# A change to a kernel

A Trainium2 kernel in Tile for eight cores. Each change is traced through the code before it is run; then its result is given, and at the end why.

## The inputs

From the reference program:

~~~python
kernel_name = 'mk_macaron_d1_jaxref_r4_8cde1e'
~~~

The reference program's inputs, by name, type and shape, before any split over the cores:

~~~text
L0_attn_x: bfloat16 [2, 2048, 256]
L0_attn_in_proj_w: bfloat16 [1024, 256]
L0_attn_conv_w: bfloat16 [512, 4]
L0_attn_conv_b: bfloat16 [512]
L0_attn_x_proj_w: bfloat16 [96, 512]
L0_attn_dt_proj_w: bfloat16 [512, 64]
L0_attn_dt_proj_b: bfloat16 [512]
L0_attn_A_log: bfloat16 [512, 16]
L0_attn_D: bfloat16 [512]
L0_attn_out_proj_w: bfloat16 [256, 512]
L0_attn_c_fc_w: bfloat16 [512, 256]
L0_attn_c_proj_w: bfloat16 [256, 512]
L0_ffn_gate_w: bfloat16 [8, 256]
L0_ffn_gate_b: bfloat16 [8]
L0_ffn_W1: bfloat16 [8, 256, 1024]
L0_ffn_b1: bfloat16 [8, 1024]
L0_ffn_W2: bfloat16 [8, 1024, 256]
L0_ffn_b2: bfloat16 [8, 256]
~~~

## The kernel

This version passes the check below. Parts that the changes do not touch are left out, as marked.

~~~python
from contextlib import ExitStack, contextmanager
import concourse.bass as bass
import concourse.tile as tile
from concourse import mybir
from concourse.kernels.custom_comms.mesh import (
    tile_mesh_allgather_device,
    tile_mesh_alltoall_device,
    tile_mesh_reducescatter_device,
)
BF = mybir.dt.bfloat16
F32 = mybir.dt.float32
U32 = mybir.dt.uint32
I32 = mybir.dt.int32
I16 = mybir.dt.int16
ALU = mybir.AluOpType
# ... lines 16 to 21 stand in the diff
RMS_EPS = 1.1920928955078125e-07
def input_shard_spec():
    q = ("core_b", "hbm")
    a = ("core_a", "core_b", "hbm")
# ... lines 26 to 36 left out
class K:
    def __init__(self, tc, ins, outs, es):
        self.tc, self.nc, self.ins, self.out = tc, tc.nc, ins, outs[0]
        self.cst = es.enter_context(tc.sbuf_pool(name="cst", bufs=1))
        self.keep = es.enter_context(tc.sbuf_pool(name="keep", bufs=1))
        self.st = es.enter_context(tc.sbuf_pool(name="st", bufs=3))
        self.dr = es.enter_context(tc.tile_pool(name="dr", bufs=1, space=bass.MemoryType.DRAM))
        self.pa = es.enter_context(tc.psum_pool(name="pa", bufs=4))
        self.pb = es.enter_context(tc.psum_pool(name="pb", bufs=4))
# ... lines 46 to 48 left out
    def ps(self, shape, dt=F32, pool=None):
        self.nt += 1
        if pool is None:
            return self.pa.tile(shape, dt, name=f"psa{self.nt}", tag="a")
        return pool.tile(shape, dt, name=f"psb{self.nt}", tag="b")
    def setup(self):
        nc, ins, c = self.nc, self.ins, self.cst
# ... lines 56 to 58 left out
        self.xin = c.tile([128, 4, 256], BF, name="xin")
        first = []
        for h in range(2):
            first.append(nc.sync.dma_start(out=self.xin[:, 2 * h:2 * h + 2, :],
# ... lines 63 to 67 left out
        nc.scalar.dma_start(out=self.gb[:], in_=ins["L0_ffn_gate_b"][:].unsqueeze(0).to_broadcast([128, 8]))
# ... lines 69 to 91 left out
        self.h128 = c.tile([128, NH], I16, name="h128")
# ... lines 93 to 96 left out
        self.idb = c.tile([128, 128], BF, name="idb")
# ... lines 98 to 124 left out
        self.part = [self.dr.tile([4096, 256], BF, name=f"part{i}") for i in range(2)]
# ... lines 126 to 140 left out
    def warm(self, n):
        p = self.ps([128, 512], pool=self.pb)
        for i in range(n):
            self.nc.tensor.matmul(p[:], self.idb[:], self.zero[:, 0:512], start=(i == 0), stop=(i == n - 1))
    def load_mamba(self):
        nc, ins = self.nc, self.ins
# ... lines 147 to 149 left out
        self.in_order(d, *self.first)
        self.w_small = small = self.stg.tile([128, 4, 5], BF, name="small")
        self.w_own = own = self.stg.tile([128, 18], BF, name="own")
        with nc.allow_non_contiguous_dma("small vectors"):
            ld.dma_start(out=small[:, :, 0:4], in_=ins["L0_attn_conv_w"].rearrange("(k p) c -> p k c", p=128))
            ld.dma_start(out=small[:, :, 4:5], in_=ins["L0_attn_conv_b"].rearrange("(k p o) -> p k o", p=128, o=1))
            ld.dma_start(out=own[:, 0:16], in_=ins["L0_attn_A_log"][:, :])
            ld.dma_start(out=own[:, 16:17], in_=ins["L0_attn_dt_proj_b"][:].unsqueeze(1))
            ld.dma_start(out=own[:, 17:18], in_=ins["L0_attn_D"][:].unsqueeze(1))
# ... lines 159 to 168 left out
    def setup_mamba(self):
        nc, c = self.nc, self.cst
        win, _, _, xpw, dtw, wo, cf, cp = self.w_win,\
            self.w_small,\
            self.w_own,\
# ... lines 174 to 182 left out
        p = self.ps([128, 4, 96], BF)
        for m in range(4):
            nc.tensor.transpose(p[:, m, :], xpw[:, m * 128:(m + 1) * 128], self.idb[0:96, 0:96])
        for lo, hi, to in ((0, 64, 0), (80, 96, 64), (64, 80, 80)):
            nc.scalar.copy(self.xpT[:, :, to:to + hi - lo], p[:, :, lo:hi])
# ... lines 188 to 193 left out
                [wo[:, k, j * 128:(j + 1) * 128] for j in range(4) for k in range(2)], "v")
        self.tr(self.cpT[:].rearrange("p j (a b) -> p (j a) b", a=2),
                [cp[:, k, j * 128:(j + 1) * 128] for j in range(4) for k in range(2)], "s")
        self.tr(self.cfT[:].rearrange("p k (a b) -> p (k a) b", a=4),
# ... lines 198 to 215 stand in the diff
        for k in range(4):
            if m == 0:
# ... lines 218 to 224 stand in the diff
            self.tr(self.WkT[:, m].rearrange("p a b c -> p (a b) c"),
                    [self.wk4[m][:, k, h * 128:(h + 1) * 128] for k in range(4) for h in range(2)],
                    "s" if m % 2 else "v")
    def after(self, inst, *others):
        for o in others:
            self.tc.add_manual_dep(
                inst.ins, o.ins.name,
                mybir.DependencyInfo(mybir.DependencyClass.Sync, mybir.DependencyReason.DATA),
                reason="start order")
    def in_order(self, inst, *others):
        for o in others:
            self.tc.add_manual_dep(
                inst.ins, o.ins.name,
                mybir.DependencyInfo(mybir.DependencyClass.NoSync, mybir.DependencyReason.SCHED_ONLY),
                reason="issue order")
    def zero_part(self, li, *others):
        dv = self.part[li][:, :].rearrange("(p r) d -> p (r d)", p=128)
        self.zeroed[li] = [self.nc.sync.dma_start(out=dv[:, j * 1024:(j + 1) * 1024], in_=self.zero[:])
                           for j in range(8)]
        for j, d in enumerate(self.zeroed[li]):
            self.after(d, others[min(j, len(others) - 1)])
    def stats(self, x, name):
        nc = self.nc
        n = x.shape[1]
        st = self.st.tile([128, n, 6], F32, name=f"{name}_st", tag=f"bnst{n}")
        mv = self.st.tile([128, n, 2], F32, name=f"{name}_mv", tag=f"bnmv{n}")
        for k in range(n):
            nc.vector.bn_stats(st[:, k, :], x[:, k, :])
        for k in range(n):
            nc.vector.bn_aggr(mv[:, k, :], st[:, k, :])
        return mv
    def rsqrt(self, out, v):
        nc = self.nc
        nc.scalar.activation(out, v, AF.Ln)
        nc.scalar.activation(out, out, AF.Exp, scale=-0.5)
    @contextmanager
    def scope(self, name, **pools):
        old = {k: getattr(self, k, None) for k in pools}
        with ExitStack() as es:
            for k, n in pools.items():
                setattr(self, k, es.enter_context(self.tc.sbuf_pool(name=f"{name}_{k}", bufs=n, reuse_waits="tile")))
            yield
        for k, v in old.items():
            setattr(self, k, v)
# ... lines 269 to 288 left out
    def route_stats(self, li, h, x):
        nc = self.nc
        mv = self.stats(x[:, 2 * h:2 * h + 2], f"m{li}{h}")
# ... lines 292 to 295 left out
    def route_shift(self, li, h, mv, rs):
        nc = self.nc
        gs = self.st.tile([128, 2, 8], F32, name=f"gs{li}{h}", tag="gs")
        for t in range(2):
            nc.vector.tensor_scalar(gs[:, t, :], self.ngs[:], mv[:, t, 0:1], rs[:, t, :], ALU.mult, ALU.mult)
        nc.vector.tensor_tensor(gs[:], gs[:], self.gb[:].unsqueeze(1).to_broadcast([128, 2, 8]), ALU.add)
        return gs
    def route_norm(self, li, h, x, mv, rs, eng):
        xnb = self.keep.tile([128, 2, 256], BF, name=f"xnb{li}{h}", tag=f"xnb{h}")
        def step(k):
            eng.tensor_scalar(xnb[:, k, :], x[:, 2 * h + k, :], mv[:, k, 0:1], rs[:, k, :],
                              ALU.subtract, ALU.mult)
        return xnb, [lambda k=k: step(k) for k in range(2)]
    def route_pick(self, li, h, lp, rs, gs, fill=()):
        nc, st = self.nc, self.st
        fill = list(fill)
        lg = st.tile([128, 2, 8], F32, name=f"lg{li}{h}", tag="lg")
        for t in range(2):
            nc.vector.scalar_tensor_tensor(lg[:, t, :], lp[:, t, :], rs[:, t, :], gs[:, t, :], ALU.mult, ALU.add)
        srt = st.tile([128, 2, 8], F32, name=f"srt{li}{h}", tag="srt")
        idx = st.tile([128, 2, 8], U32, name=f"idx{li}{h}", tag="idx")
# ... lines 317 to 322 left out
        ex = st.tile([128, 2, 8], F32, name=f"ex{li}{h}", tag="ex")
        nc.vector.tensor_tensor(ex[:], srt[:], srt[:, :, 0:1].to_broadcast([128, 2, 8]), ALU.subtract)
        nc.scalar.activation(ex[:], ex[:], AF.Exp)
        ri = self.keep.tile([128, 2, 2], F32, name=f"si{li}{h}", tag=f"si{h}")
# ... lines 327 to 329 left out
        z = st.tile([128, 2, 1], F32, name=f"z{li}{h}", tag="z")
        nc.vector.reduce_sum(z[:], ex[:], axis=AX.X)
        nc.vector.reciprocal(z[:], z[:])
        rp = self.keep.tile([128, 2, 2], F32, name=f"sp{li}{h}", tag=f"sp{h}")
        nc.vector.tensor_tensor(rp[:], ex[:, :, 0:2], z[:].to_broadcast([128, 2, 2]), ALU.mult)
        return ri, rp
    def route_send(self, li, items):
        tc, xd = self.tc, self.xd[li]
        sends = [(self.ri[li][:, h], r[0][:].rearrange("p k c -> p (k c)"), "R p c -> S p R c") for h, r, _ in items]
        sends += [(self.rp[li][:, h], r[1][:].rearrange("p k c -> p (k c)"), "R p c -> S p R c") for h, r, _ in items]
        sends += [(xd[h * 2048:(h + 1) * 2048, :], xnb[:], "R p k d -> S (R k p) d") for h, _, xnb in items]
        n = len(sends)
        with tc.collective(replica_groups=G8, shared_outs=[o for o, _, _ in sends], sems=n) as cc:
            inc = [cc.remote_dma_broadcast_einops(o, i, remote_sem=cc.sems[j], repeat=r)
                   for j, (o, i, r) in enumerate(sends)]
# ... lines 345 to 359 stand in the diff
        riv, rpv = [t[:].rearrange("p h (b q) (k c) -> p b h (q k) c", b=2, c=2) for t in (self.ri[li], self.rp[li])]
        def by_token(t):
            return t.rearrange("p (b h g) -> p b h g", b=2, h=2)
        def small(name, dt=F32, two=True):
# ... lines 364 to 366 left out
        M = small("M", BF)
        for c in range(2):
            nc.vector.tensor_scalar(by_token(M[:, c, :]), riv[:, :, :, :, c], self.ecol[:], None, ALU.is_equal)
        Mv = M[:].rearrange("p c g -> p (c g)")
        ct = self.ps([128, 2, 64])
        nc.tensor.matmul(ct[:, 0, :], self.ones[:], Mv, start=True, stop=True)
        nc.tensor.matmul(ct[:, 1, :], self.U[:], Mv, start=True, stop=True)
        self.warm(6)
        inc = small("inc")
        for c in range(2):
            blocks = ct[:, 0, c * 32:(c + 1) * 32]
            nc.vector.tensor_tensor_scan(inc[:, c, :], self.ones[:, 0:32], blocks, float(c * CAP), ALU.mult, ALU.add)
        pos = small("pos")
        nc.vector.tensor_tensor(pos[:].rearrange("p c g -> p (c g)"), ct[:, 1, :],
                                inc[:].rearrange("p c g -> p (c g)"), ALU.add)
        keep = small("kept")
        for c in range(2):
            nc.vector.scalar_tensor_tensor(keep[:, c, :], pos[:, c, :], float((c + 1) * CAP), M[:, c, :],
                                           ALU.is_le, ALU.mult)
        pr = small("pr")
        for c in range(2):
            nc.gpsimd.tensor_tensor(by_token(pr[:, c, :]), rpv[:, :, :, :, c], by_token(keep[:, c, :]), ALU.mult)
        prob = small("prob", two=False)
        nc.gpsimd.tensor_tensor(prob[:], pr[:, 0, :], pr[:, 1, :], ALU.add)
        sl = small("sl")
        nc.vector.tensor_tensor(sl[:], pos[:], keep[:], ALU.mult)
        slot = small("slot", I16, two=False)
        nc.vector.scalar_tensor_tensor(slot[:], sl[:, 0, :], -1.0, sl[:, 1, :], ALU.add, ALU.add)
        hi = small("hi", I16, two=False)
        nc.vector.tensor_single_scalar(hi[:], slot[:], 32640, ALU.bitwise_and)
# ... lines 397 to 404 stand in the diff
            nc.scalar.activation(R[:, sj, 0, :], oh[:, sj], AF.Copy, scale=self.iop[:])
            nc.gpsimd.tensor_tensor(R[:, sj, 1, :], oh[:, sj], self.blk[:, sj].unsqueeze(2).to_broadcast([128, 16, NH]),
                                    ALU.mult)
            nc.gpsimd.tensor_tensor(R[:, sj, 2, :], oh[:, sj], prob[:, sj].unsqueeze(2).to_broadcast([128, 16, NH]),
                                    ALU.mult)
        if li == 0:
            self.scale_taps(3)
        inv = self.ps([128, 3, NH])
        for j in range(4):
            ohl = wk.tile([128, 128, 8], BF, name=f"ohl{li}{j}", tag=f"ohl{j}")
            nc.vector.tensor_tensor(ohl[:], lo[:, j * 8:(j + 1) * 8].unsqueeze(1).to_broadcast([128, 128, 8]),
                                    lon[:], ALU.is_equal)
            for g in range(8):
                nc.tensor.matmul(inv[:].rearrange("p a b -> p (a b)"), ohl[:, :, g],
# ... lines 419 to 425 stand in the diff
        nc.vector.scalar_tensor_tensor(tokf[:], sv[:, 1, :], 128.0, sv[:, 0, :], ALU.mult, ALU.add)
        gi = wk.tile([128, NH], U32, name=f"gi{li}", tag="gi")
        nc.vector.tensor_scalar(gi[:], tokf[:], -128.0, 0.0, ALU.add, ALU.max)
        emp = wk.tile([128, NH], F32, name=f"emp{li}", tag="emp")
        nc.vector.tensor_scalar(emp[:], tokf[:], 128.0, 16384.0, ALU.is_lt, ALU.mult)
        si = wk.tile([128, NH], U32, name=f"si{li}", tag="si")
        nc.vector.scalar_tensor_tensor(si[:], tokf[:], -128.0, emp[:], ALU.add, ALU.max)
        xg = wk.tile([128, NH, 256], BF, name=f"xg{li}", tag="xg")
        ga = [nc.gpsimd.indirect_dma_start(out=xg[:, h, :], out_offset=None, in_=xd[:, :],
# ... lines 435 to 442 stand in the diff
            XT = rot.tile([128, 2, 256], BF, name=f"XT{li}_{ch}", tag="XT")
            p = self.ps([128, 2, 2, 128], BF)
            for s in range(2):
                for k in range(2):
                    nc.tensor.transpose(p[:, k, s, :], xg[:, ch * 2 + s, k * 128:(k + 1) * 128], self.idb[:])
            nc.vector.tensor_copy(XT[:], p[:].rearrange("p k s c -> p k (s c)"))
            return XT
        def hidden(ch, XT):
            hm = rot.tile([128, 8, 256], BF, name=f"hm{li}_{ch}", tag="hm")
            for f in range(8):
                p = self.ps([128, 256], pool=self.pb)
# ... lines 454 to 458 left out
                else:
                    nc.vector.tensor_scalar(hm[:, f, :], p[:], self.b1[:, f:f + 1], 0.0, ALU.add, ALU.max)
            return hm
        def rows(ch, hm):
            for s in range(2):
                h = ch * 2 + s
                pb2 = rot.tile([128, 256], BF, name=f"pb2{li}_{h}", tag="pb2")
                nc.scalar.activation(pb2[:], self.b2[:], AF.Copy, scale=sv[:, 2, h:h + 1])
                p = self.ps([128, 256])
# ... lines 468 to 470 left out
                yb = rot.tile([128, 256], BF, name=f"yb{li}_{h}", tag="yb")
                nc.vector.scalar_tensor_tensor(yb[:], p[:], sv[:, 2, h:h + 1], pb2[:], ALU.mult, ALU.add)
                sc = nc.gpsimd.indirect_dma_start(out=part[:, :],
# ... lines 474 to 478 left out
                self.scat.append(sc)
        XT = turn(0)
        for ch in range(NH // 2):
            hm = hidden(ch, XT)
            if ch + 1 < NH // 2:
                XT = turn(ch + 1)
# ... lines 485 to 512 stand in the diff
        self.hal = wk.tile([128, 2, 9, 6], BF, name="hal")
        nc.gpsimd.memset(self.hal[:, :, 0, :], 0.0)
        self.dt = wk.tile([128, 2048], F32, name="dt")
        self.BT = wk.tile([128, 2, 8, 16], BF, name="BT")
        self.D = [[], []]
        self.dtuT = wk.tile([128, 2, 8, 128], BF, name="dtuT")
        self.us = [wk.tile([128, 8, 256], BF, name=f"us{h}") for h in range(2)]
        self.zs = [wk.tile([128, 4, 256], BF, name=f"zs{h}") for h in range(2)]
        self.ur = [wk.tile([128, 8, 256], BF, name=f"ur{h}") for h in range(2)]
        self.dl = [wk.tile([64, 8, 256], BF, name=f"dl{h}") for h in range(2)]
        self.Ba = [wk.tile([128, 8, 32], F32, name=f"Ba{h}") for h in range(2)]
        self.cd = [self.dr.tile([8, 16, 256], BF, name=f"cd{h}") for h in range(2)]
# ... lines 525 to 554 stand in the diff
                              self.ha[h][:].rearrange("p (b q) c -> p b q c", b=2))
        hv = self.hal[:].rearrange("p b n c -> p (b n) c")
        nc.vector.tensor_copy(self.xh[:, :, h, 0:3].unsqueeze(1),
                              hv[:, bass.ds((self.pid // 4) * 9 + (self.q + 4 * h), 1), :]
                              .rearrange("p o (k c) -> p o k c", k=2))
    def gates_mm(self, h, m2):
        nc, xh = self.nc, self.xh
        p = self.ps([128, 2, 256], pool=self.pb)
        for m in range(2):
            for k in range(2):
                nc.tensor.matmul(p[:, m, :], self.WzT[:, 2 * m2 + m, k, :], xh[:, k, h, 3:259],
# ... lines 566 to 569 left out
    def project(self, h):
        nc, xh, us = self.nc, self.xh, self.us[h]
        for m in range(4):
            p = self.ps([128, 256])
            for j in range(4):
                for k in range(2):
                    nc.tensor.matmul(p[:], self.WkT[:, m, j, k, :], xh[:, k, h, j:j + 256],
# ... lines 577 to 579 left out
    def send(self, h):
        nc, tc, wk = self.nc, self.tc, self.wk
        us = self.us[h]
        p = self.ps([80, 256])
        for m in range(4):
            nc.tensor.matmul(p[:], self.xpT[:, m, 0:80], us[:, m, :], start=(m == 0), stop=(m == 3))
        xl = wk.tile([80, 256], BF, name=f"xl{h}")
        nc.vector.tensor_copy(xl[:], p[:])
        p = self.ps([128, 2, 16])
        for t in range(2):
            for m in range(4):
                nc.tensor.matmul(p[:, t, :], us[:, m, t * 128:(t + 1) * 128], self.xpT[:, m, 80:96],
                                 start=(m == 0), stop=(m == 3))
        bt = wk.tile([128, 32], F32, name=f"bt{h}")
        nc.vector.tensor_copy(bt[:], p[:].rearrange("p t s -> p (t s)"))
        ur, dl, Ba, cd = self.ur[h], self.dl[h], self.Ba[h], self.cd[h]
        with tc.collective(replica_groups=G8, shared_outs=[ur[:], dl[:], Ba[:], cd[:, :, :]], sems=4) as cc:
            n = [cc.remote_dma_broadcast_einops(dl[:], xl[0:64, :], remote_sem=cc.sems[0], repeat="R p t -> S p R t"),
                 cc.remote_dma_broadcast_einops(Ba[:], bt[:], remote_sem=cc.sems[1], repeat="R p t -> S p R t"),
                 cc.remote_dma_broadcast_einops(ur[:], us[:], remote_sem=cc.sems[2], rearrange="R p S t -> S p R t"),
                 cc.remote_dma_broadcast_einops(cd[:, :, :], xl[64:80, :], remote_sem=cc.sems[3],
                                                repeat="R p t -> S R p t")]
            for i, o in enumerate((dl[:], Ba[:], ur[:], cd[:, :, :])):
                cc.wait_inc(cc.sems[i], n[i], acquire=[o])
    def steps_a(self, h):
        nc = self.nc
        b1k = self.b4 * 256
        dlf = self.dl[h][:].rearrange("p r t -> p (r t)")
        self.sp = []
        for t2 in range(2):
            p = self.ps([128, 512])
            nc.tensor.matmul(p[:], self.dtT[:, 0, :], dlf[:, bass.ds(b1k + t2 * 512, 512)], start=True, stop=True)
            m = self.rot2.tile([128, 512], F32, name=f"spm{h}{t2}", tag="spm")
            nc.vector.tensor_scalar(m[:], p[:], self.dt_b, 30.0, ALU.add, ALU.min)
# ... lines 614 to 620 stand in the diff
        dtu = []
        for t2 in range(2):
            sl = slice(h * 1024 + t2 * 512, h * 1024 + (t2 + 1) * 512)
            p, m = self.sp[t2]
            nc.vector.scalar_tensor_tensor(self.dt[:, sl], p[:], self.dt_b, m[:], ALU.add, ALU.max)
# ... lines 626 to 637 stand in the diff
            nc.gpsimd.tensor_copy(self.BT[:, h].rearrange("p (r k) s -> p r (k s)", r=4),
                                  self.Ba[h][:, bass.ds(self.b4, 4), :])
        D = self.wk.tile([128, 8, 4, 32], BF, name=f"D{h}{sg}")
        nc.gpsimd.tensor_tensor(D[:], self.m32[:].unsqueeze(1).unsqueeze(1).to_broadcast([128, 8, 4, 32]),
# ... lines 642 to 652 stand in the diff
        if i == 0:
            self.dB[gr] = self.rot2.tile([128, 4, 8, 4, 32], BF, name=f"dB{gr}", tag="dB")
        D = self.D[h][sg]
        p = self.ps([128, 4, 4, 32])
        for c in range(4):
            nc.tensor.matmul(p[:, c], self.dtuT[32 * j:32 * j + 32, h, cq * 4 + c, :],
                             D[32 * j:32 * j + 32, cq * 4 + c, :, :], start=True, stop=True,
                             tile_position=(32 * j, 0))
        o, src = self.dB[gr][:, :, cq * 4:cq * 4 + 4, j, :], p[:].rearrange("p c s t -> p s c t")
        if split and j % 2:
            nc.vector.tensor_copy(o, src)
        else:
            nc.scalar.copy(o, src)
    def load_C(self, gr):
        nc, h, sg = self.nc, gr // 4, gr % 4
        Cb = self.Cb[gr] = self.rot2.tile([128, 4, 1024], BF, name=f"Cb{gr}", tag="Cb")
        for s in range(4):
            nc.sync.dma_start(out=Cb[:, s].rearrange("p (r t) -> p r t", r=4),
                              in_=self.cd[h][bass.ds(self.b4, 4), 4 * sg + s, :].unsqueeze(0)
                              .to_broadcast([128, 4, 256]))
    def collect(self, n, halves=(0, 1)):
        nc, h, s = self.nc, n // 16, n % 16
        if s == 0:
            self.yp[h] = [self.ps([128, 512], pool=self.pb) for _ in range(2)]
        if s == 1:
            urf = self.ur[h][:].rearrange("p r t -> p (r t)")
            for t2 in range(2):
                nc.tensor.matmul(self.yp[h][t2][:], self.idD[:], urf[:, bass.ds(self.b4 * 256 + t2 * 512, 512)],
                                 start=False, stop=False)
        for t2 in halves:
            nc.tensor.matmul(self.yp[h][t2][:], self.idb[:], self.g[n][:, t2 * 512:(t2 + 1) * 512],
                             start=(s == 0), stop=(s == 15))
            if s == 15:
                for r in range(2):
                    (nc.vector.tensor_copy if h and r else nc.scalar.copy)(
                        self.ys[:, bass.ds(self.b4 + 2 * t2 + r, 1), :].rearrange("p r t -> p (r t)"),
                        self.yp[h][t2][:, r * 256:(r + 1) * 256])
        if s == 15 and 1 in halves:
            yr = self.yr[h] = self.wk.tile([128, 8, 256], BF, name=f"yr{h}", tag="yr")
            tile_mesh_alltoall_device(self.tc, yr[:], self.ys[:], replica_groups=G8)
    def scan(self, hooks):
        nc = self.nc
        for n in range(32):
            h, s, gr, si = n // 16, n % 16, n // 4, n % 4
            if si == 0 and gr < 7:
                self.load_C(gr + 1)
            if n + 1 < 32 and n + 1 not in self.dA:
                self.decay(n + 1)
            H = self.rot4.tile([128, 1024], BF, name=f"H{n}", tag="H")
            g = self.g[n] = self.rot4.tile([128, 1024], BF, name=f"g{n}", tag="g")
            b = self.dB[gr][:, si].rearrange("p c j t -> p (c j t)")
            init = self.hl[:, s:s + 1] if h else 0.0
            for t2 in range(2 if n == 31 else 1):
# ... lines 706 to 712 stand in the diff
            if h == 0:
                nc.gpsimd.tensor_copy(self.hl[:, s:s + 1], H[:, 1023:1024])
            if gr < 7:
                for i in ((0, 1, 2), (3, 4, 5), (6, 7), ())[si]:
                    self.inputs(gr + 1, i)
# ... lines 718 to 725 left out
    def back_gate(self, h):
        nc = self.nc
        yz = self.yz = self.wk.tile([128, 4, 256], BF, name=f"yz{h}", tag="yz")
        for t in range(2):
            sl = slice(t * 128, t * 128 + 128)
            nc.vector.tensor_tensor(yz[:, :, sl], self.yr[h][:, bass.ds(self.b4, 4), sl], self.zs[h][:, :, sl],
                                    ALU.mult)
    def pair(self, h, w, dt=F32):
        if h:
            return [self.ps([128, w], dt) for _ in range(2)]
        p = self.ps([128, 2, w], dt)
# ... lines 737 to 744 left out
    def back_turn(self, h, x2):
        nc, wk = self.nc, self.wk
        xb = wk.tile([128, 2, 256], BF, name=f"xb{h}", tag="xb")
        hT = self.hT = wk.tile([128, 2, 256], BF, name=f"hT{h}", tag="hT")
        for t in range(2):
            nc.vector.tensor_tensor(xb[:, t], x2[:, 2 * h + t], self.po[t][:], ALU.add)
        pT = self.pair(h, 256, BF)
        for t in range(2):
            for k in range(2):
                nc.tensor.transpose(pT[t][:, k * 128:(k + 1) * 128], xb[:, t, k * 128:(k + 1) * 128], self.idb[:])
# ... lines 755 to 757 left out
            else:
                nc.scalar.copy(o, src)
        for t in range(2):
            nc.vector.tensor_tensor(x2[:, 2 * h + t], x2[:, 2 * h + t], self.po[t][:], ALU.add)
    def back_stats(self, h, x1, x2):
        nc = self.nc
        x1, x2 = x1[:, 2 * h:2 * h + 2], x2[:, 2 * h:2 * h + 2]
        nc.gpsimd.tensor_tensor(x1, x1, x2, ALU.add)
        self.mvr = self.stats(x2, f"r{h}")
    def back_scale(self, h):
        nc, mv = self.nc, self.mvr
        ms = self.ms = self.st.tile([128, 2, 1], F32, name=f"rms{h}", tag="rms")
        nc.vector.tensor_tensor(ms[:], mv[:, :, 0:1], mv[:, :, 0:1], ALU.mult)
        nc.vector.scalar_tensor_tensor(ms[:], ms[:], RMS_EPS, mv[:, :, 1:2], ALU.add, ALU.add)
        nc.vector.reciprocal(ms[:], ms[:])
    def back_up(self, h, e2):
# ... lines 774 to 776 left out
        p = self.ps([128, 2, 256])
# ... lines 778 to 783 left out
        nc.vector.tensor_tensor(self.hd[:, 2 * e2:2 * e2 + 2, :], r[:], r[:], ALU.mult)
# ... lines 785 to 791 left out
    def back_add(self, h, x1):
        for t in range(2):
            x = x1[:, 2 * h + t]
            self.nc.vector.scalar_tensor_tensor(x, self.po[t][:], self.ms[:, t, :], x, ALU.mult, ALU.add)
    def run(self):
        nc, tc = self.nc, self.tc
        nc.scalar.preload_act_table_set("natural_log_exp_and_others")
        x1 = self.keep.tile([128, 4, 256], F32, name="x1")
        x2 = self.keep.tile([128, 4, 256], F32, name="x2")
        xo = self.keep.tile([128, 4, 256], BF, name="xo")
        E = mybir.EngineType
        with tc.manual_schedule(engines={E.PE, E.Activation, E.DVE}):
            self.setup()
            with self.scope("ld", stg=1, wk=1):
                self.load_mamba()
                x = self.xin
# ... lines 808 to 813 left out
                      self.route_pick(0, 1, lp[1], sv[1][1], gs[1], nm[0][1])]
                self.warm(8)
                for f in nm[1][1]:
# ... lines 817 to 843 stand in the diff
        for m2 in range(2):
            self.gates_mm(1, m2)
        self.send(0)
# ... lines 847 to 850 left out
        nc.scalar.preload_act_table_set("natural_log_exp_and_others")
        self.steps_a(0)
        self.send(1)
# ... lines 854 to 865 stand in the diff
            r["n"], fs = self.route_norm(1, 0, x1, *r["s"], nc.gpsimd)
            for f in fs:
                f()
        def shift():
            r["g"] = self.route_shift(1, 0, *r["s"])
        def turn():
            r["t"] = self.route_logits(1, 0, x1)
        def logits():
            r["l"] = self.route_mm(1, r["t"])
        def both(*fs):
            def f():
                for g in fs:
# ... lines 878 to 888 stand in the diff
            23: both(lambda: self.back_stats(0, x1, x2), lambda: self.back_scale(0)),
            24: lambda: self.back_up(0, 0),
            25: lambda: self.back_up(0, 1),
            26: lambda: self.back_down(0),
            27: lambda: self.back_add(0, x1),
            28: both(turn, stats),
            29: both(logits, shift),
        })
        self.warm(7)
# ... lines 898 to 900 left out
        self.back_turn(1, x2)
        self.back_stats(1, x1, x2)
# ... lines 903 to 906 left out
        self.back_add(1, x1)
        xT = self.route_logits(1, 1, x1)
        lp = self.route_mm(1, xT)
        self.warm(6)
        sv = self.route_stats(1, 1, x1)
        xnb, fs = self.route_norm(1, 1, x1, *sv, nc.gpsimd)
# ... lines 913 to 916 left out
    def gather_out(self, xo):
        nc, tc = self.nc, self.tc
        xa = [self.wk.tile([128, 8, 512], BF, name=f"xa{h}") for h in range(2)]
        with tc.collective(replica_groups=G8, shared_outs=[x[:] for x in xa], sems=2) as cc:
            inc = [cc.remote_dma_broadcast_einops(xa[h][:], xo[:, 2 * h:2 * h + 2, :].rearrange("p k d -> p (k d)"),
                                                  remote_sem=cc.sems[h], repeat="R p c -> S p R c") for h in range(2)]
            for h in range(2):
                cc.wait_inc(cc.sems[h], inc[h], acquire=[xa[h][:]])
        for h in range(2):
            for b in range(2):
                nc.sync.dma_start(
                    out=self.out[b, h * 1024:(h + 1) * 1024, :].rearrange("(q k p) d -> p (q k) d", p=128, k=2),
                    in_=xa[h][:, b * 4:(b + 1) * 4, :].rearrange("p q (k d) -> p (q k) d", k=2))
# ... lines 930 to 932 left out
~~~

## The check

Each version is built for the chip and then run in the instruction-level simulator with its race detector on. The run must end, and the outputs must be finite and agree with the reference within bounds. A version can fail by a data race, a semaphore race, a deadlock, NaN or inf, wrong values, a read of memory that it has not written, or a refusal by the build. The simulator fills memory that was never written with NaN and refuses most reads of bytes that still belong to an earlier tile. Tile gives a tile its slot at its first write; tiles of one tag take their slots in the order in which the code first writes them, while other ready work may be reordered; a deadlock over slots is found when the kernel is built.

## Change 1, to the kernel above

~~~diff
--- before.py
+++ after.py
@@ -16,6 +16,7 @@
 AF = mybir.ActivationFunctionType
 AX = mybir.AxisListType
 G8 = [list(range(8))]
+FRONT = [(0, 1), (0, 0), (1, 1), (1, 0)]
 CAP = 640
 NH = 10
 LN_EPS = 1e-5
@@ -198,18 +199,20 @@
                 [cf[:, j, k * 128:(k + 1) * 128] for k in range(2) for j in range(4)], "v")
     def scale_small(self):
         nc, c = self.nc, self.cst
-        small, own = self.w_small, self.w_own
+        small = self.w_small
         self.sm = c.tile([128, 4, 5], F32, name="sm")
         self.in_order(nc.gpsimd.tensor_copy(self.sm[:], small[:]), self.sent)
+        self.wk4 = {}
+    def scale_own(self):
+        nc, c = self.nc, self.cst
         so = c.tile([128, 18], F32, name="so")
-        self.in_order(nc.gpsimd.tensor_copy(so[:], own[:]), self.sent)
+        nc.gpsimd.tensor_copy(so[:], self.w_own[:])
         self.dt_b = so[:, 16:17]
         self.A = c.tile([128, 16], F32, name="A")
         nc.scalar.activation(self.A[:], so[:, 0:16], AF.Exp)
         nc.gpsimd.tensor_scalar(self.A[:], self.A[:], -1.0, None, ALU.mult)
         self.idD = c.tile([128, 128], BF, name="idD")
         nc.gpsimd.tensor_scalar(self.idD[:], self.idb[:], so[:, 17:18], None, ALU.mult)
-        self.wk4 = []
     def scale_taps(self, m):
         nc, win = self.nc, self.w_win
         w = self.stg.tile([128, 4, 256], BF, name=f"wk4_{m}")
@@ -218,7 +221,7 @@
                 nc.gpsimd.tensor_scalar(w[:, k, :], win[:, m, :], self.sm[:, m, k:k + 1], None, ALU.mult)
             else:
                 nc.scalar.activation(w[:, k, :], win[:, m, :], AF.Copy, scale=self.sm[:, m, k:k + 1])
-        self.wk4.append(w)
+        self.wk4[m] = w
     def setup_taps(self):
         self.WkT = self.cst.tile([128, 4, 4, 2, 128], BF, name="WkT")
         for m in range(4):
@@ -345,15 +348,6 @@
             self.sent = cc.last_trigger
             for j in range(n):
                 cc.wait_inc(cc.sems[j], inc[j], acquire=[sends[j][0]])
-    def experts(self, li, x, out, then=None):
-        with self.scope(f"moe{li}", ewk=1, erot=3):
-            self.expert_rows(li)
-            p = self.combine(li)
-            if then:
-                for i in range(2):
-                    self.residual(p, i, x, out)
-                then()
-        return p
     def expert_rows(self, li):
         nc, tc, wk, rot = self.nc, self.tc, self.ewk, self.erot
         xd = self.xd[li]
@@ -397,8 +391,8 @@
         lo = small("lo", I16, two=False)
         nc.vector.tensor_single_scalar(lo[:], slot[:], 127, ALU.bitwise_and)
         oh = wk.tile([128, 32, NH], BF, name=f"oh{li}", tag="oh")
-        nc.vector.tensor_tensor(oh[:], hi[:].unsqueeze(2).to_broadcast([128, 32, NH]),
-                                self.h128[:].unsqueeze(1).to_broadcast([128, 32, NH]), ALU.is_equal)
+        ohi = nc.vector.tensor_tensor(oh[:], hi[:].unsqueeze(2).to_broadcast([128, 32, NH]),
+                                      self.h128[:].unsqueeze(1).to_broadcast([128, 32, NH]), ALU.is_equal)
         R = wk.tile([128, 32, 3, NH], BF, name=f"R{li}", tag="R")
         for j in range(2):
             sj = slice(16 * j, 16 * j + 16)
@@ -419,7 +413,7 @@
                                  R[:, j * 8 + g].rearrange("p a b -> p (a b)"),
                                  start=(j + g == 0), stop=(j * 8 + g == 31))
         if li:
-            self.warm(8)
+            self.warm(16)
         sv = wk.tile([128, 3, NH], F32, name=f"sv{li}", tag="sv")
         nc.vector.tensor_copy(sv[:], inv[:])
         tokf = wk.tile([128, NH], F32, name=f"tokf{li}", tag="tokf")
@@ -435,8 +429,10 @@
                                            in_offset=bass.IndirectOffsetOnAxis(ap=gi[:, h:h + 1], axis=0))
               for h in range(NH)]
         if li == 0:
-            self.zero_part(0, *ga)
+            self.zero_part(0, ohi, ohi, ohi, *ga)
             self.setup_mamba()
+            self.scale_own()
+            self.scale_taps(0)
         part = self.part[li]
         self.scat = []
         def turn(ch):
@@ -485,28 +481,26 @@
             rows(ch, hm)
         if li == 0:
             self.setup_taps()
-    def combine(self, li):
+    def combine(self, li, order, warm):
         nc, tc, wk = self.nc, self.tc, self.ewk
-        rcv = [wk.tile([128, 8, 2, 256], BF, name=f"rcv{li}_{i}", tag=f"rcv{i}") for i in range(2)]
-        pv = self.part[li][:, :].rearrange("(h s k p) d -> h s k p d", h=2, s=8, k=2)
-        with tc.collective(replica_groups=G8, shared_outs=[r[:] for r in rcv], sems=2) as cc:
+        rcv = [wk.tile([128, 8, 256], BF, name=f"rcv{li}_{i}", tag=f"rcv{i}") for i in range(4)]
+        pv = self.part[li][:, :].rearrange("(h s k p) d -> h k s p d", h=2, s=8, k=2)
+        with tc.collective(replica_groups=G8, shared_outs=[r[:] for r in rcv], sems=4) as cc:
             inc = []
-            for i in range(2):
-                inc.append(cc.remote_dma_broadcast_einops(rcv[i][:], pv[i], remote_sem=cc.sems[i],
-                                                          rearrange="R S k p d -> S p R k d"))
+            for i, (h, k) in enumerate(order):
+                inc.append(cc.remote_dma_broadcast_einops(rcv[i][:], pv[h, k], remote_sem=cc.sems[i],
+                                                          rearrange="R S p d -> S p R d"))
                 self.after(cc.last_trigger, *self.scat)
-            for i in range(2):
+            for i in range(4):
                 cc.wait_inc(cc.sems[i], inc[i], acquire=[rcv[i][:]])
-        p = [self.ps([128, 512], pool=self.pb) for _ in range(2)]
-        for i in range(2):
+        self.warm(warm)
+        def total(i, x, out):
+            h, k = order[i]
+            p = self.ps([128, 256], pool=self.pb)
             for r in range(8):
-                nc.tensor.matmul(p[i][:], self.idb[:], rcv[i][:, r].rearrange("p k d -> p (k d)"),
-                                 start=(r == 0), stop=(r == 7))
-        return p
-    def residual(self, p, i, x, out):
-        self.nc.vector.scalar_tensor_tensor(out[:, 2 * i:2 * i + 2, :].rearrange("p k d -> p (k d)"), p[i][:], 0.5,
-                                            x[:, 2 * i:2 * i + 2, :].rearrange("p k d -> p (k d)"),
-                                            ALU.mult, ALU.add)
+                nc.tensor.matmul(p[:], self.idb[:], rcv[i][:, r], start=(r == 0), stop=(r == 7))
+            nc.vector.scalar_tensor_tensor(out[:, 2 * h + k, :], p[:], 0.5, x[:, 2 * h + k, :], ALU.mult, ALU.add)
+        return total
     def mamba_tiles(self):
         nc, wk = self.nc, self.wk
         self.xh = wk.tile([128, 2, 2, 259], BF, name="xh")
@@ -525,30 +519,41 @@
         self.hl = wk.tile([128, 16], BF, name="hl")
         self.ys = wk.tile([128, 8, 256], BF, name="ys")
         nc.gpsimd.memset(self.ys[:], 0.0)
-    def norm(self, h, x1, x2):
+    def norm(self, h, t, x1, between=()):
         nc, wk = self.nc, self.wk
-        x1, x2 = x1[:, 2 * h:2 * h + 2], x2[:, 2 * h:2 * h + 2]
-        mv = self.stats(x1, f"n{h}")
-        w = self.st.tile([128, 2, 2, 1], F32, name=f"nw{h}", tag="nw")
-        nc.vector.tensor_scalar(w[:, 0], mv[:, :, 1:2], LN_EPS, None, ALU.add)
-        nc.vector.tensor_scalar(w[:, 1], mv[:, :, 1:2], 1.0 + RMS_EPS, RMS_EPS * LN_EPS, ALU.mult, ALU.add)
+        b = 2 * h + t
+        st = self.st.tile([128, 6], F32, name=f"n{b}_st", tag="nst")
+        mv = wk.tile([128, 2], F32, name=f"n{b}_mv")
+        w = wk.tile([128, 2], F32, name=f"nw{b}")
+        nc.vector.bn_stats(st[:], x1[:, b, :])
+        for f in between:
+            f()
+        nc.vector.bn_aggr(mv[:], st[:])
+        nc.vector.tensor_scalar(w[:, 0:1], mv[:, 1:2], LN_EPS, None, ALU.add)
+        nc.vector.tensor_scalar(w[:, 1:2], mv[:, 1:2], 1.0 + RMS_EPS, RMS_EPS * LN_EPS, ALU.mult, ALU.add)
         self.rsqrt(w[:], w[:])
-        xm = self.xm[h] = wk.tile([128, 2, 256], BF, name=f"xm{h}", tag=f"xm{h}")
+        self.nw[b] = mv, w
+    def scaled(self, h, t, x1):
+        nc, b = self.nc, 2 * h + t
+        mv, w = self.nw[b]
+        xm = self.xm[b] = self.wk.tile([128, 256], BF, name=f"xm{b}")
+        nc.vector.tensor_scalar(xm[:], x1[:, b, :], mv[:, 0:1], w[:, 1:2], ALU.subtract, ALU.mult)
+    def normed(self, h, x1, x2):
+        for b in (2 * h, 2 * h + 1):
+            mv, w = self.nw[b]
+            self.nc.gpsimd.tensor_scalar(x2[:, b, :], x1[:, b, :], mv[:, 0:1], w[:, 0:1], ALU.subtract, ALU.mult)
+    def turn(self, h, t):
+        nc, tc, wk, xm, xh = self.nc, self.tc, self.wk, self.xm[2 * h + t], self.xh
+        p = self.ps([128, 2, 128], BF)
         for k in range(2):
-            nc.vector.tensor_scalar(xm[:, k, :], x1[:, k, :], mv[:, k, 0:1], w[:, 1, k, :], ALU.subtract, ALU.mult)
-        for k in range(2):
-            nc.gpsimd.tensor_scalar(x2[:, k, :], x1[:, k, :], mv[:, k, 0:1], w[:, 0, k, :], ALU.subtract, ALU.mult)
-    def turn(self, h):
-        nc, tc, wk, xm, xh = self.nc, self.tc, self.wk, self.xm[h], self.xh
-        p = self.ps([128, 2, 2, 128], BF)
-        for t in (1, 0):
-            for k in range(2):
-                nc.tensor.transpose(p[:, k, t, :], xm[:, t, k * 128:(k + 1) * 128], self.idb[:])
-        hs = wk.tile([128, 6], BF, name=f"hs{h}")
-        nc.scalar.copy(hs[:].rearrange("p (k c) -> p k c", k=2), p[:, :, 1, 125:128])
-        nc.vector.tensor_copy(xh[:, :, h, 3:259], p[:].rearrange("p k t c -> p k (t c)"))
-        ha = self.ha[h] = wk.tile([128, 8, 6], BF, name=f"ha{h}")
-        tile_mesh_allgather_device(tc, ha[:], hs[:], "R p c -> S p R c", replica_groups=G8)
+            nc.tensor.transpose(p[:, k, :], xm[:, k * 128:(k + 1) * 128], self.idb[:])
+        if t:
+            hs = wk.tile([128, 6], BF, name=f"hs{h}")
+            nc.scalar.copy(hs[:].rearrange("p (k c) -> p k c", k=2), p[:, :, 125:128])
+        nc.vector.tensor_copy(xh[:, :, h, 3 + t * 128:131 + t * 128], p[:])
+        if t:
+            ha = self.ha[h] = wk.tile([128, 8, 6], BF, name=f"ha{h}")
+            tile_mesh_allgather_device(tc, ha[:], hs[:], "R p c -> S p R c", replica_groups=G8)
     def halo(self, h):
         nc = self.nc
         nc.vector.tensor_copy(self.hal[:, :, 4 * h + 1:4 * h + 5, :],
@@ -614,7 +619,7 @@
             nc.scalar.activation(m[:], m[:], AF.Exp)
             nc.scalar.activation(m[:], m[:], AF.Ln, bias=1.0)
             self.sp.append((p, m))
-    def steps_b(self, h, then=None):
+    def steps_b(self, h):
         nc = self.nc
         b1k = self.b4 * 256
         urf = self.ur[h][:].rearrange("p r t -> p (r t)")
@@ -626,12 +631,12 @@
             dtu.append(self.rot2.tile([128, 512], BF, name=f"dtu{h}{t2}", tag="dtu"))
             nc.vector.tensor_tensor(dtu[t2][:], self.dt[:, sl], urf[:, bass.ds(b1k + t2 * 512, 512)], ALU.mult)
         for t2 in range(2):
+            if h == 0:
+                self.decay(0, (t2,))
             p = self.ps([128, 4, 128], BF)
             for c in range(4):
                 nc.tensor.transpose(p[:, c, :], dtu[t2][:, c * 128:(c + 1) * 128], self.idb[:])
-            nc.scalar.copy(self.dtuT[:, h, t2 * 4:(t2 + 1) * 4, :], p[:])
-            if then:
-                then(t2)
+            (nc.scalar.copy if h or t2 == 0 else nc.vector.tensor_copy)(self.dtuT[:, h, t2 * 4:(t2 + 1) * 4, :], p[:])
     def diag(self, h, sg):
         nc = self.nc
         if sg == 0:
@@ -642,11 +647,13 @@
                                 self.BT[:, h, :, 4 * sg:4 * sg + 4].unsqueeze(3).to_broadcast([128, 8, 4, 32]),
                                 ALU.mult)
         self.D[h].append(D)
-    def decay(self, n):
+    def decay(self, n, halves=None):
         h, s = n // 16, n % 16
-        dA = self.rot.tile([128, 1024], F32, name=f"dA{n}", tag="dA")
-        self.nc.scalar.activation(dA[:], self.dt[:, h * 1024:(h + 1) * 1024], AF.Exp, scale=self.A[:, s:s + 1])
-        self.dA[n] = dA
+        if n not in self.dA:
+            self.dA[n] = self.rot.tile([128, 1024], F32, name=f"dA{n}", tag="dA")
+        for lo, hi in [(t2 * 512, t2 * 512 + 512) for t2 in halves] if halves else [(0, 1024)]:
+            self.nc.scalar.activation(self.dA[n][:, lo:hi], self.dt[:, h * 1024 + lo:h * 1024 + hi], AF.Exp,
+                                      scale=self.A[:, s:s + 1])
     def inputs(self, gr, i, split=False):
         nc = self.nc
         h, sg, cq, j = gr // 4, gr % 4, i // 4, i % 4
@@ -706,7 +713,7 @@
                 sl = slice(t2 * 512, t2 * 512 + 512) if n == 31 else slice(0, 1024)
                 sc = nc.vector.tensor_tensor_scan(H[:, sl], self.dA[n][:, sl], b[:, sl], H[:, 511:512] if t2 else init,
                                                   ALU.mult, ALU.add)
-                (nc.vector if n in (3, 6, 9, 12, 15, 30, 31) else nc.gpsimd).tensor_tensor(
+                (nc.vector if n in (3, 6, 15, 30, 31) else nc.gpsimd).tensor_tensor(
                     g[:, sl], H[:, sl], self.Cb[gr][:, si, sl], ALU.mult)
             if n == 5:
                 self.zero_part(1, sc)
@@ -817,27 +824,38 @@
                     f()
                 self.route_send(0, [(h, rt[h], nm[h][0]) for h in range(2)])
                 self.scale_small()
-                for m in range(3):
+                for m in (1, 2):
                     self.scale_taps(m)
-                p = self.experts(0, self.xin, x1)
+                with self.scope("moe0", ewk=1, erot=3):
+                    self.expert_rows(0)
+                    total = self.combine(0, FRONT, 12)
             with self.scope("mb", wk=1, rot=3, rot2=2, rot4=5):
-                self.mamba(p, x1, x2)
+                self.mamba(total, x1, x2)
             with self.scope("fin", wk=1):
-                self.experts(1, x1, xo, lambda: self.gather_out(xo))
-    def mamba(self, p, x1, x2):
+                with self.scope("moe1", ewk=1, erot=3):
+                    self.expert_rows(1)
+                    total = self.combine(1, [(0, 0), (0, 1), (1, 0), (1, 1)], 10)
+                    for i in range(4):
+                        total(i, x1, xo)
+                    self.gather_out(xo)
+    def mamba(self, total, x1, x2):
         nc = self.nc
         self.zp, self.ha, self.yr, self.yp, self.dA, self.dB, self.Cb, self.g = {}, {}, {}, {}, {}, {}, {}, {}
-        self.xm = {}
+        self.xm, self.nw = {}, {}
         self.mamba_tiles()
-        self.residual(p, 0, self.xin, x1)
-        self.norm(0, x1, x2)
-        self.turn(0)
+        for i, (h, t) in enumerate(FRONT):
+            total(i, self.xin, x1)
+            if i:
+                last = FRONT[i - 1]
+                self.norm(h, t, x1, [lambda: self.scaled(*last, x1)])
+                self.turn(*last)
+            else:
+                self.norm(h, t, x1)
         for m2 in range(2):
             self.gates_mm(0, m2)
-        self.residual(p, 1, self.xin, x1)
-        self.norm(1, x1, x2)
+        self.scaled(*FRONT[3], x1)
         self.halo(0)
-        self.turn(1)
+        self.turn(*FRONT[3])
         for m2 in range(2):
             self.gates_act(0, m2)
         self.project(0)
@@ -854,12 +872,13 @@
         self.load_C(0)
         for sg in range(4):
             self.diag(0, sg)
-        def units(t2):
-            for i in range(4):
-                self.inputs(0, 4 * t2 + i, split=True)
-            if t2 == 0:
-                self.decay(0)
-        self.steps_b(0, units)
+        for sg in range(2):
+            self.diag(1, sg)
+        self.steps_b(0)
+        for h in range(2):
+            self.normed(h, x1, x2)
+        for i in range(8):
+            self.inputs(0, i, split=True)
         r = {}
         def stats():
             r["s"] = self.route_stats(1, 0, x1)
@@ -878,11 +897,10 @@
                     g()
             return f
         self.scan({
-            2: lambda: self.diag(1, 0),
-            5: lambda: self.diag(1, 1),
-            8: both(lambda: self.diag(1, 2), lambda: self.steps_a(1)),
+            4: lambda: self.diag(1, 2),
+            7: lambda: self.diag(1, 3),
+            8: lambda: self.steps_a(1),
             9: lambda: self.steps_b(1),
-            11: lambda: self.diag(1, 3),
             20: lambda: self.back_gate(0),
             21: lambda: self.back_out(0),
             22: lambda: self.back_turn(0, x2),
~~~

### Trace

1. The diff in order.
 - `FRONT` is a constant.
 - `scale_small` is split: `so`, `dt_b`, `A` and `idD` move to `scale_own`, and `wk4` becomes a dict.
 - `experts` goes away.
 - `oh`'s write gets the name `ohi`; `warm(8)` becomes `warm(16)`; `zero_part(0, ...)` gets earlier anchors; `scale_own` and `scale_taps(0)` follow `setup_mamba`.
 - `combine` receives into four `rcv` tiles of [128, 8, 256] with four semaphores, and returns a closure `total`.
 - `norm`, `scaled` and `turn` work on one 128-row block each, `normed` on the two of `h`.
 - `steps_b` and `decay` fill `dA0` in halves; one `dtuT` copy changes engine.
 - In the scan, the products at n = 9 and 12 move to GpSimd.
 - `run` opens `moe0` itself and calls `self.mamba(total, ...)` after it; the `diag(1, ·)` calls move.

2. Taps. `scale_small` sets `wk4 = {}`, then taps 1 and 2 run, then tap 3 inside `expert_rows`, then tap 0 after `setup_mamba`. `setup_taps` reads `self.wk4[m]` for m = 0 to 3 at the end of `expert_rows`, so all four keys exist. The tiles are named `wk4_{m}` in `stg`, which is still open. Closed.

3. `scale_own`. Does `setup_mamba` need `A`, `idD` or `dt_b` earlier? Its unpacking skips `self.w_small` and `self.w_own`, and the printed uses of the three are in `steps_a`, `decay` and `collect`, all later. `so` is filled by `nc.gpsimd.tensor_copy(so[:], self.w_own[:])` from SBUF, and the following operands are SBUF too. It closes on that call order.

4. `zero_part(0, ohi, ohi, ohi, *ga)`: `others` has 3 + 10 = 13 entries. j = 0, 1, 2 take `ohi`, j = 3 takes ga[0], j = 7 takes ga[4]. The zero DMAs only need `self.zero` and an unread `part`. The waits of the scatters on `self.zeroed` sit in left-out lines that are unchanged. Nothing there is weakened.

5. `combine` shapes. `pv` is "h k s p d"; `pv[h, k]` is [8, 128, 256], and "R S p d -> S p R d" lands as [128, 8, 256] per receiver. Sem i belongs to `rcv[i]` and is waited on with `inc[i]`. Four tiles of 4096 bytes equal the former two of 8192. `total` uses [128, 256] fp32, 1 KiB, within one PSUM bank, with start at r = 0 and stop at r = 7. Sound in itself.

6. Per-block norm. For i = 0, `norm(0,1)`. For i = 1, `norm(0,0)` runs `scaled(0,1)` in `between`, when `self.nw[1]` exists, then `turn(0,1)`. For i = 3, `scaled(1,1)` and `turn(1,1)`; afterwards `scaled(1,0)`, `halo(0)`, `turn(1,0)`. The lambda reading `last` is called before `last` changes. `turn(0,0)` at i = 2 completes `xh[..., 0, 3:259]` (columns 3 to 130 and 131 to 258) before `gates_mm(0, ·)`. `ha[0]` comes from `turn(0,1)`, before `halo(0)`. The `mv`, `w` and `xm` names are unique. Closed.

7. `normed` moves to after `steps_b(0)`. It reads x1 before `back_stats` at hook 23 changes x1, and writes x2 before `back_turn` at hook 22. Tile orders both accesses. Closed.

8. `decay(0, (0,))` and `(1,)` fill columns 0:512 and 512:1024 of `dA0`, both after the loop that writes `self.dt`. At n = 0 the scan asks for 1, and finds `dA[0]` complete. `diag(1, 0)` and `diag(1, 1)` follow `send(1)`, whose `wait_inc` acquires `Ba[1]`; the appends stay in the order 0, 1, 2, 3, and `inputs(4, ·)` starts at n = 12. The GpSimd products at 9 and 12 read `H` and `Cb`, both SBUF. The VectorE copy to `dtuT` reads PSUM legally. All closed.

9. Lifetime of `rcv`. `rcv = [wk.tile(...)]` with `wk = self.ewk`, opened by `with self.scope("moe0", ewk=1, erot=3)`. That block ends right after `total = self.combine(0, FRONT, 12)`, and `ld` ends too. `mb` is then opened, and only there does `total(i, self.xin, x1)` issue `nc.tensor.matmul(p[:], self.idb[:], rcv[i][:, r], ...)`. Formerly these matmuls stood inside `combine`, and only PSUM from `pb` crossed the scope. So does anything keep the bytes of `rcv`?

10. The scopes nest as a stack, so `mb` takes the space of `ld` and `moe0`. The printed `wk` tiles of `mb` in bytes per partition: xh 2072, dt 8192, dtuT 4096, us 8192, zs 4096, ur 8192, dl 8192, Ba 2048, ys 4096, and smaller ones, about 49 KiB before the `n{b}_mv` tiles; dA, dB, Cb, H and g add about 64 KiB. `moe0` stands above `ld`'s staging (wk4 alone 8 KiB) and its printed tiles include ohl 8 KiB, xg 5 KiB and rcv 16 KiB. An overlap of `mb` with `rcv` is practically sure; exactly which tile meets it cannot be computed, since parts are left out.

11. Follow the reuse. The release of a tile depends on all its accessors, so a `mb` tile over `rcv[3]` waits for the matmuls of `total(3)`. PE, Activation and DVE keep the code's order. DVE after `total(0)` must do `nc.vector.bn_aggr(mv[:], st[:])` into a `wk` tile, and then write `w` and `xm1`. PE after `total(1)` must do the transposes of `turn(0,1)`, which read `xm1`, and only later the matmuls of `total(2)` and `total(3)`. If `mv`, `w` or `xm1` lies over `rcv[2]` or `rcv[3]`, or `xh` over `rcv[3]`, DVE waits for PE and PE for DVE: a cycle.

12. Alternatively, if leaving the pool frees the bytes without the later readers, the GpSimd memset of `ys` or another `mb` tile takes them, and `total` reads a dead tile. Neither route has a line that holds `rcv` open during `mamba`.

13. Weighing: steps 2 to 8 close. The fault is the read of `rcv` outside `moe0`. By the release rule it should show first as a slot cycle found by the build, with a read of another tile's bytes as the second candidate. A pass would need `rcv` to miss every tile written between `total(0)` and `total(3)` that would close such a cycle. The forecast is a deadlock.

Verdict before the run: it deadlocks (chance of passing: 27 in 100).

### Result

The version deadlocked.

~~~text
concourse.bass_interp.DeadlockException: Deadlock detected!
Core 0, ins I-996, BassTilePoolBoundary (release boundary of pool moe0_ewk) from kernel.py::266 deadlocked waiting for instruction I-1111, InstMatmult from kernel.py::501 to complete in instruction I-996
Core 0, ins I-996, BassTilePoolBoundary (release boundary of pool moe0_ewk) from kernel.py::266 deadlocked waiting for instruction I-1086, InstMatmult from kernel.py::501 to complete in instruction I-996
Core 0, ins I-996, BassTilePoolBoundary (release boundary of pool mo
~~~

## Trying a fix

Steps 9 and 11 found it: the boundary I-996 of moe0_ewk (line 266) waits for I-1111 and I-1086, `total`'s matmuls (line 501); the third line is cut. `rcv` must live inside `mb`; the `Cb` and `dB` slots, idle until the totals end, hold it without extra space.

~~~diff
--- before.py
+++ after.py
@@ -483,6 +483,8 @@
             self.setup_taps()
     def combine(self, li, order, warm):
-        nc, tc, wk = self.nc, self.tc, self.ewk
-        rcv = [wk.tile([128, 8, 256], BF, name=f"rcv{li}_{i}", tag=f"rcv{i}") for i in range(4)]
+        nc, tc = self.nc, self.tc
+        pool = self.ewk if li else self.rot2
+        rcv = [pool.tile([128, 8, 256], BF, name=f"rcv{li}_{i}", tag=f"rcv{i}" if li else ("Cb", "dB")[i // 2])
+               for i in range(4)]
         pv = self.part[li][:, :].rearrange("(h s k p) d -> h k s p d", h=2, s=8, k=2)
         with tc.collective(replica_groups=G8, shared_outs=[r[:] for r in rcv], sems=4) as cc:
@@ -829,6 +831,6 @@
                 with self.scope("moe0", ewk=1, erot=3):
                     self.expert_rows(0)
-                    total = self.combine(0, FRONT, 12)
             with self.scope("mb", wk=1, rot=3, rot2=2, rot4=5):
+                total = self.combine(0, FRONT, 12)
                 self.mamba(total, x1, x2)
             with self.scope("fin", wk=1):
~~~

With `combine(0, ...)` inside `mb`, no reader of a `moe0` tile follows its boundary. Two 4096-byte tiles fit the two 8192-byte slots of each tag, and `Cb0` and `dB0` are first written after all four totals, so no cycle over slots arises and `mb` does not grow. Layer 1 stays in `ewk`. The risks are a remote receive over bytes that `ld` or `moe0` held, and a second fault that the deadlock hid. Chance of passing: 77 in 100.

The patched version passed the check.

The run confirms that `rcv` needs a pool that stays open over `total`; the patched version was not run on a chip. The patch cures the fault. `rcv` now shares the slots of `Cb` and `dB`. These lie in `mb`. `rcv` need not live inside `mb`, as the try says: `self.keep` stays open too and is another place, if 16 KiB more fit there. The two hunks need each other: `self.rot2` is a pool only inside `mb`, and `self.ewk` is not one there until `moe1` opens.

## Why change 1 failed

The message shows that the release boundary of `moe0_ewk` waits for matmuls on its `rcv` tiles, though the code writes those matmuls after the pool's close. PE, Activation and DVE keep code order, and the writes to `mv`, `w` and `xm` between the totals likely need the space behind that boundary. Before the change the matmuls on `rcv` stood inside `combine`, within the scope, and only the PSUM tiles `p` crossed it.

On a chip. The build stops while the instructions are being ordered, so no program exists and nothing reaches a chip.

The trace in hindsight. Step 9 decided it.

Step 3 lists the printed uses as "in `steps_a`, `decay` and `collect`"; `steps_b` also reads `self.dt_b`. It is later too, so the conclusion stands. The recounted sums of step 10 hold: 49176 bytes for the listed tiles, 64 KiB for dA, dB, Cb, H and g.

Steps 11 and 13 made the cycle depend on an `mb` tile lying over a single `rcv` tile and waiting for that tile's own readers. The message shows a wait at the boundary of the pool, which does not rule that cycle out, and leaves the rest unprinted. It settles step 12: the bytes were not freed early. Step 4 leaned on left-out scatter lines; the patched version does not touch those. Of the lines closed in steps 2 to 8 it changes only the allocation of `rcv` and the place of the call to `combine`, and it passed. No second fault showed.

To carry over. When a change returns a closure or moves a call past the end of a pool's scope, list every tile the deferred code still reads or writes, and check that its pool stays open until the last such access, above all where engines keep code order.
